# Deferring the last block of each Strassen-style product into the next product, interleaving the token-selection rounds, and rebalancing the SBUF pools

A Trainium2 kernel in Tile, reviewed for correctness before it was run.

## The reference

~~~python
import numpy as np
import jax
import jax.numpy as jnp
def _softmax(x, axis=-1):
    return jax.nn.softmax(x, axis=axis)
def _gelu(x):
    return jax.nn.gelu(x, approximate=True)
def _silu(x):
    return jax.nn.silu(x)
def _sigmoid(x):
    return jax.nn.sigmoid(x)
def _layernorm(x, axis=-1, eps=1e-05):
    m = jnp.mean(x, axis=axis, keepdims=True)
    v = jnp.var(x, axis=axis, keepdims=True)
    return (x - m) / jnp.sqrt(v + eps)
def _scatter_add(tgt, idx, src, axis=0):
    return tgt.at[idx].add(src)
def _segment_sum(src, seg, n):
    return jax.ops.segment_sum(src, seg, n)
kernel_name = 'mk_prb_d1_jaxref_r2_31404b'
def setup_inputs(seed: int=0):
    np.random.seed(seed)
    _w = jnp.asarray
    def _L0_attn_setup():
        import jax, jax.numpy as jnp
        import numpy as np
        D_MODEL = 1024
        NHEAD = 16
        LN_EPS = 1e-05
        key = jax.random.key(seed)
        ks = jax.random.split(key, 6)
        scale = 1.0 / np.sqrt(D_MODEL)
        return {'x': jax.random.normal(ks[0], (4, 2048, D_MODEL), dtype=jnp.float32), 'Wq': jax.random.normal(ks[1], (D_MODEL, D_MODEL), dtype=jnp.float32) * scale, 'Wv': jax.random.normal(ks[2], (D_MODEL, D_MODEL), dtype=jnp.float32) * scale, 'Wg': jax.random.normal(ks[3], (D_MODEL, D_MODEL), dtype=jnp.float32) * scale, 'Wo': jax.random.normal(ks[4], (D_MODEL, D_MODEL), dtype=jnp.float32) * scale, 'beta': jnp.full((NHEAD,), -0.2, dtype=jnp.float32), 'ln_g': jnp.ones((D_MODEL,), dtype=jnp.float32), 'ln_b': jnp.zeros((D_MODEL,), dtype=jnp.float32)}
    _L0_attn_in = _L0_attn_setup()
    def _L0_ffn_setup():
        import jax, jax.numpy as jnp
        import numpy as np
        B, S, D = (1, 512, 1024)
        E, K, F = (64, 8, 384)
        C = 128
        def _moe(x, router_w, w1, v1, w2):
            T = x.shape[0]
            logits = x @ router_w.T
            probs = jax.nn.softmax(logits, axis=-1)
            wts, idx = jax.lax.top_k(probs, K)
            wts = wts / jnp.sum(wts, axis=-1, keepdims=True)
            R = T * K
            e_flat = idx.reshape(-1)
            tok = jnp.arange(R) // K
            order = jnp.argsort(e_flat)
            e_s, tok_s = (e_flat[order], tok[order])
            w_s = wts.reshape(-1)[order]
            counts = jnp.bincount(e_flat, length=E)
            starts = jnp.cumsum(counts) - counts
            pos = jnp.arange(R) - starts[e_s]
            valid = pos < C
            pos_c = jnp.minimum(pos, C - 1)
            xg = jnp.zeros((E, C, D), x.dtype).at[e_s, pos_c].add(jnp.where(valid[:, None], x[tok_s], 0.0))
            h = jax.nn.silu(jnp.einsum('ecd,efd->ecf', xg, w1)) * jnp.einsum('ecd,efd->ecf', xg, v1)
            y = jnp.einsum('ecf,efd->ecd', h, w2)
            yr = y[e_s, pos_c] * jnp.where(valid, w_s, 0.0)[:, None]
            return jnp.zeros((T, D), x.dtype).at[tok_s].add(yr)
        key = jax.random.key(seed)
        k0, k1, k2, k3, k4 = jax.random.split(key, 5)
        return {'hidden_states': jax.random.normal(k0, (B, S, D), jnp.float32), 'router_w': jax.random.normal(k1, (E, D), jnp.float32) * 0.02, 'w1': jax.random.normal(k2, (E, F, D), jnp.float32) * 0.02, 'v1': jax.random.normal(k3, (E, F, D), jnp.float32) * 0.02, 'w2': jax.random.normal(k4, (E, F, D), jnp.float32) * 0.02}
    _L0_ffn_in = _L0_ffn_setup()
    _d = {'L0_attn_x': _L0_attn_in['x'], 'L0_attn_Wq': _L0_attn_in['Wq'], 'L0_attn_Wv': _L0_attn_in['Wv'], 'L0_attn_Wg': _L0_attn_in['Wg'], 'L0_attn_Wo': _L0_attn_in['Wo'], 'L0_attn_beta': _L0_attn_in['beta'], 'L0_attn_ln_g': _L0_attn_in['ln_g'], 'L0_attn_ln_b': _L0_attn_in['ln_b'], 'L0_ffn_router_w': _L0_ffn_in['router_w'], 'L0_ffn_w1': _L0_ffn_in['w1'], 'L0_ffn_v1': _L0_ffn_in['v1'], 'L0_ffn_w2': _L0_ffn_in['w2']}
    _x0 = _d['L0_attn_x']
    _d['L0_attn_x'] = jax.random.normal(jax.random.fold_in(jax.random.key(seed), 1), (4, 1024, 1024), dtype=_x0.dtype)
    del _x0
    return _d
def reference(L0_attn_x, L0_attn_Wq, L0_attn_Wv, L0_attn_Wg, L0_attn_Wo, L0_attn_beta, L0_attn_ln_g, L0_attn_ln_b, L0_ffn_router_w, L0_ffn_w1, L0_ffn_v1, L0_ffn_w2):
    def _L0_attn_ref(x, Wq, Wv, Wg, Wo, beta, ln_g, ln_b):
        import jax, jax.numpy as jnp
        import numpy as np
        D_MODEL = 1024
        NHEAD = 16
        LN_EPS = 1e-05
        B, S, D = x.shape
        H = NHEAD
        Dh = D // H
        q = (x @ Wq).reshape(B, S, H, Dh)
        v = (x @ Wv).reshape(B, S, H, Dh)
        lam = jax.nn.sigmoid(beta)[None, :, None]
        v_t = jnp.moveaxis(v, 1, 0)
        def step(prev, vt):
            new = lam * prev + vt
            return (new, new)
        _, rest = jax.lax.scan(step, v_t[0], v_t[1:])
        states = jnp.concatenate([v_t[:1], rest], axis=0)
        states = jnp.moveaxis(states, 0, 1)
        y = (q * states).reshape(B, S, D)
        mu = jnp.mean(y, axis=-1, keepdims=True)
        var = jnp.var(y, axis=-1, keepdims=True)
        y = (y - mu) * jax.lax.rsqrt(var + LN_EPS) * ln_g + ln_b
        gate = jax.nn.silu(x @ Wg)
        y = y * gate
        return y @ Wo
    def _L0_ffn_ref(hidden_states, router_w, w1, v1, w2):
        import jax, jax.numpy as jnp
        import numpy as np
        B, S, D = (1, 512, 1024)
        E, K, F = (64, 8, 384)
        C = 128
        def _moe(x, router_w, w1, v1, w2):
            T = x.shape[0]
            logits = x @ router_w.T
            probs = jax.nn.softmax(logits, axis=-1)
            wts, idx = jax.lax.top_k(probs, K)
            wts = wts / jnp.sum(wts, axis=-1, keepdims=True)
            R = T * K
            e_flat = idx.reshape(-1)
            tok = jnp.arange(R) // K
            order = jnp.argsort(e_flat)
            e_s, tok_s = (e_flat[order], tok[order])
            w_s = wts.reshape(-1)[order]
            counts = jnp.bincount(e_flat, length=E)
            starts = jnp.cumsum(counts) - counts
            pos = jnp.arange(R) - starts[e_s]
            valid = pos < C
            pos_c = jnp.minimum(pos, C - 1)
            xg = jnp.zeros((E, C, D), x.dtype).at[e_s, pos_c].add(jnp.where(valid[:, None], x[tok_s], 0.0))
            h = jax.nn.silu(jnp.einsum('ecd,efd->ecf', xg, w1)) * jnp.einsum('ecd,efd->ecf', xg, v1)
            y = jnp.einsum('ecf,efd->ecd', h, w2)
            yr = y[e_s, pos_c] * jnp.where(valid, w_s, 0.0)[:, None]
            return jnp.zeros((T, D), x.dtype).at[tok_s].add(yr)
        b, s, d = hidden_states.shape
        x = hidden_states.transpose(1, 0, 2).reshape(s * b, d)
        out = _moe(x, router_w, w1, v1, w2)
        return out.reshape(s, b, d).transpose(1, 0, 2)
    x = L0_attn_x
    xn = _layernorm(x, axis=-1)
    x = x + _L0_attn_ref(xn, L0_attn_Wq, L0_attn_Wv, L0_attn_Wg, L0_attn_Wo, L0_attn_beta, L0_attn_ln_g, L0_attn_ln_b) + _L0_ffn_ref(xn, L0_ffn_router_w, L0_ffn_w1, L0_ffn_v1, L0_ffn_w2)
    return x
_drawn_inputs = setup_inputs
def setup_inputs(seed=0):
    import zlib
    import numpy as np
    out = dict(_drawn_inputs(seed))
    spreads = {'L0_attn_beta': (-0.20000000298023224, 0.6),
     'L0_attn_ln_g': (1.0, 0.2),
     'L0_attn_ln_b': (0.0, 0.1)}
    factors = {'L0_ffn_router_w': 3.898, 'L0_ffn_w1': 3.554, 'L0_ffn_v1': 3.427, 'L0_ffn_w2': 3.444}
    for name, (base, spread) in spreads.items():
        noise = np.random.default_rng([zlib.crc32(name.encode()), seed]).standard_normal(out[name].shape)
        drawn = base * np.exp(spread * noise) if base else spread * noise
        out[name] = jnp.asarray(drawn.astype(out[name].dtype))
    for name, factor in factors.items():
        out[name] = (out[name] * factor).astype(out[name].dtype)
    return out
~~~

## The kernel before

This version passed the check below.

~~~python
from contextlib import ExitStack
import concourse.bass as bass
import concourse.tile as tile
from concourse import mybir
from concourse._compat import with_exitstack
from concourse.masks import make_identity
F32 = mybir.dt.float32
I32 = mybir.dt.int32
AF = mybir.ActivationFunctionType
ALU = mybir.AluOpType
AX = mybir.AxisListType
PSUM = bass.MemoryType.PSUM
DRAM = bass.MemoryType.DRAM
P = 128
B, S, D = 4, 1024, 1024
NTOK = B * S
KD = D // P
KH = KD // 2
SH = S // 2
NM = SH // P
E, K, F, C = 64, 8, 384, 128
KF = F // P
ROW = D + E
NROW = NTOK + C
EPS = 1e-5
EXP_MIN = -87.3
TAKEN = -1.0e30
NSLOT = 7
BLOCKS = ((0, 0), (1, 0), (1, 1), (0, 1))
def left_sums(eng, t):
    eng.tensor_tensor(t[:, 4], t[:, 3], t[:, 2], ALU.add)
    eng.tensor_tensor(t[:, 5], t[:, 4], t[:, 0], ALU.subtract)
    eng.tensor_tensor(t[:, 3], t[:, 0], t[:, 3], ALU.subtract)
    eng.tensor_tensor(t[:, 6], t[:, 1], t[:, 5], ALU.subtract)
def right_sums(eng, blocks, new):
    t3 = blocks["T3"] = new("T3")
    eng.tensor_tensor(t3, blocks["B22"], blocks["B12"], ALU.subtract)
    t1 = blocks["T1"] = blocks.pop("B12")
    eng.tensor_tensor(t1, t1, blocks["B11"], ALU.subtract)
    t2 = blocks["T2"] = new("T2")
    eng.tensor_tensor(t2, blocks["B22"], t1, ALU.subtract)
    t4 = blocks["T4"] = new("T4")
    eng.tensor_tensor(t4, blocks["B21"], t2, ALU.subtract)
def product(nc, psum, pool, lhs, blocks, c11, c12, c22, name):
    def acc(ps, slot, right, start, stop):
        for k in range(KH):
            nc.tensor.matmul(
                ps,
                lhsT=lhs[:, slot, k, :],
                rhs=blocks[right][:, k, :],
                start=start and k == 0,
                stop=stop and k == KH - 1,
                skip_group_check=True,
            )
    def copied(ps, part):
        t = pool.tile([P, SH], F32, tag="sc", name=f"sc{part}_{name}")
        nc.scalar.copy(t, ps)
        return t
    a = psum.tile([P, SH], F32, tag="a", name=f"pa_{name}")
    acc(a, 0, "B11", True, True)
    s1 = copied(a, 1)
    b = psum.tile([P, SH], F32, tag="b", name=f"pb_{name}")
    acc(b, 1, "B21", True, True)
    nc.vector.tensor_tensor(c11, b, s1, ALU.add)
    c = psum.tile([P, SH], F32, tag="c", name=f"pc_{name}")
    acc(c, 4, "T1", True, True)
    s5 = copied(c, 5)
    acc(a, 5, "T2", False, True)
    s2 = copied(a, 2)
    acc(c, 6, "B22", False, True)
    nc.vector.tensor_tensor(c12, c, s2, ALU.add)
    acc(a, 3, "T3", False, True)
    nc.vector.tensor_tensor(c22, a, s5, ALU.add)
    acc(a, 2, "T4", False, True)
    return a
@with_exitstack
def kernel_body(
    ctx: ExitStack,
    tc: tile.TileContext,
    x: bass.AP,
    wq: bass.AP,
    wv: bass.AP,
    wg: bass.AP,
    wo: bass.AP,
    beta: bass.AP,
    ln_g: bass.AP,
    ln_b: bass.AP,
    router: bass.AP,
    w1: bass.AP,
    v1: bass.AP,
    w2: bass.AP,
    out: bass.AP,
):
    nc = tc.nc
    const = ctx.enter_context(tc.tile_pool(name="const", bufs=1))
    dram = ctx.enter_context(tc.tile_pool(name="dram", bufs=1, space=DRAM))
    rows = dram.tile([NROW, ROW], F32, name="rows")
    gated = dram.tile([B, NM, P, 4, KH, P], F32, name="gated")
    wsum = dram.tile([3, NM, P, NSLOT, KH, P], F32, name="wsum")
    ident = const.tile([P, P], F32, name="ident")
    make_identity(nc, ident)
    idx = const.tile([P, E], I32, name="idx")
    attn_and_routing(
        tc, const, ident, rows, gated, wsum, idx, x, (wv, wq, wg), beta, ln_g, ln_b, router, out
    )
    experts_and_output(tc, ident, rows, gated, idx, wo, w1, v1, w2, out)
@with_exitstack
def attn_and_routing(
    ctx, tc, const, ident, rows, gated, wsum, idx, x, wvqg, beta, ln_g, ln_b, router, out
):
    nc = tc.nc
    xpool = ctx.enter_context(tc.tile_pool(name="x", bufs=4))
    quarter = ctx.enter_context(tc.tile_pool(name="quarter", bufs=8))
    wpool = ctx.enter_context(tc.tile_pool(name="attn_w", bufs=2))
    one = ctx.enter_context(tc.tile_pool(name="one", bufs=1))
    line = ctx.enter_context(tc.tile_pool(name="line", bufs=5))
    scratch = ctx.enter_context(tc.tile_pool(name="scratch", bufs=4))
    small = ctx.enter_context(tc.tile_pool(name="small", bufs=2))
    ps_p = ctx.enter_context(tc.tile_pool(name="ps_p", bufs=2, space=PSUM))
    ps_t = ctx.enter_context(tc.tile_pool(name="ps_t", bufs=1, space=PSUM))
    ps_r = ctx.enter_context(tc.tile_pool(name="ps_r", bufs=1, space=PSUM))
    lam = one.tile([P, KD], F32, name="lam")
    nc.scalar.dma_start(out=lam, in_=beta)
    nc.scalar.activation(lam, lam, AF.Sigmoid)
    g_sb = one.tile([P, KD], F32, name="g_sb")
    nc.scalar.dma_start(out=g_sb, in_=ln_g)
    b_sb = one.tile([P, KD], F32, name="b_sb")
    nc.scalar.dma_start(out=b_sb, in_=ln_b)
    r_sb = one.tile([P, KD, E], F32, name="r_sb")
    nc.scalar.dma_start(out=r_sb, in_=router)
    eps = one.tile([P, 1], F32, name="eps")
    nc.gpsimd.memset(eps, EPS)
    mean_w = one.tile([P, P], F32, name="mean_w")
    nc.gpsimd.memset(mean_w, 1.0 / D)
    zero = line.tile([P, D], F32, tag="line", name="zero")
    nc.vector.memset(zero, 0.0)
    nc.gpsimd.dma_start(out=rows[NTOK:NROW, 0:D], in_=zero)
    nc.gpsimd.dma_start(out=rows[NTOK:NROW, D:ROW], in_=zero[:, 0:E])
    nc.gpsimd.dma_start(out=out[NTOK:NROW, :], in_=zero)
    key_i = line.tile([E, S], I32, tag="line", name="key_i")
    nc.gpsimd.iota(key_i, pattern=[[-B, S]], base=0, channel_multiplier=0)
    key0 = one.tile([E, S], F32, name="key0")
    nc.vector.tensor_copy(key0, key_i)
    best = one.tile([E, C], F32, name="best")
    nc.vector.memset(best, 0.0)
    quarters = {}
    sels = {}
    def prep(b, h):
        blocks = quarters.setdefault(b, {})
        xs = []
        mv = small.tile([P, NM, 2], F32, tag="mv", name=f"mv_{b}_{h}")
        for j in range(NM):
            t = xpool.tile([P, D], F32, tag="x", name=f"x_{b}_{h}_{j}")
            r0 = b * S + h * SH + j * P
            nc.sync.dma_start(out=t, in_=x[r0 : r0 + P, :])
            st = small.tile([P, 2, 6], F32, tag="st", name=f"st_{b}_{h}_{j}")
            for i in range(2):
                nc.vector.bn_stats(st[:, i, :], t[:, i * 512 : (i + 1) * 512])
            nc.vector.bn_aggr(mv[:, j, :], st)
            xs.append(t)
        rs = small.tile([P, NM], F32, tag="rs", name=f"rs_{b}_{h}")
        nc.scalar.activation(rs, mv[:, :, 1], AF.Sqrt, bias=eps)
        nc.vector.reciprocal(rs, rs)
        for i in range(2):
            blocks[f"B{i + 1}{h + 1}"] = quarter.tile(
                [P, KH, SH], F32, tag="quarter", name=f"xT_{b}_{h}_{i}"
            )
        for j, t in enumerate(xs):
            nc.vector.tensor_scalar(
                t, t, mv[:, j, 0:1], rs[:, j : j + 1], ALU.subtract, ALU.mult
            )
            r0 = b * S + h * SH + j * P
            nc.gpsimd.dma_start(out=rows[r0 : r0 + P, 0:D], in_=t)
            for i in range(2):
                pt = ps_t.tile([P, KH, P], F32, tag="t", name=f"pt_{b}_{h}_{j}_{i}")
                for k in range(KH):
                    c = i * KH + k
                    nc.tensor.transpose(pt[:, k, :], t[:, c * P : (c + 1) * P], ident)
                nc.scalar.copy(blocks[f"B{i + 1}{h + 1}"][:, :, j * P : (j + 1) * P], pt)
    def route(b, h):
        blocks = quarters[b]
        lg = ps_r.tile([P, NM, E], F32, tag="r", name=f"lg_{b}_{h}")
        for i in range(2):
            for j in range(NM):
                for k in range(KH):
                    nc.tensor.matmul(
                        lg[:, j, :],
                        lhsT=blocks[f"B{i + 1}{h + 1}"][:, k, j * P : (j + 1) * P],
                        rhs=r_sb[:, i * KH + k, :],
                        start=(i == 0 and j == 0 and k == 0),
                        stop=(i == 1 and j == NM - 1 and k == KH - 1),
                        skip_group_check=True,
                    )
        wide = [P, NM, E]
        mx = small.tile([P, NM], F32, tag="mx", name=f"mx_{b}_{h}")
        nc.vector.tensor_reduce(mx, lg, AX.X, ALU.max)
        sh = small.tile(wide, F32, tag="sh", name=f"sh_{b}_{h}")
        nc.vector.tensor_tensor(sh, lg, mx.unsqueeze(2).to_broadcast(wide), ALU.subtract)
        nc.vector.tensor_scalar(sh, sh, EXP_MIN, None, ALU.max)
        sel = small.tile(wide, F32, tag="sel", name=f"sel_{b}_{h}")
        for j in range(NM):
            top = small.tile([P, K], F32, tag="top", name=f"top_{b}_{h}_{j}")
            nc.vector.max(top, sh[:, j, :])
            nc.vector.match_replace(sel[:, j, :], top, sh[:, j, :], TAKEN)
        nc.vector.tensor_tensor(sel, sel, sh, ALU.is_lt)
        nc.scalar.activation(sh, sh, AF.Exp)
        nc.vector.tensor_tensor(sh, sh, sel, ALU.mult)
        sm = small.tile([P, NM], F32, tag="sm", name=f"sm_{b}_{h}")
        nc.vector.tensor_reduce(sm, sh, AX.X, ALU.add)
        nc.vector.reciprocal(sm, sm)
        nc.vector.tensor_tensor(sh, sh, sm.unsqueeze(2).to_broadcast(wide), ALU.mult)
        r0 = b * S + h * SH
        nc.gpsimd.dma_start(
            out=rows[r0 : r0 + SH, D:ROW].rearrange("(j p) e -> p j e", p=P), in_=sh
        )
        sels[b, h] = sel
    def take(b):
        cur = one.tile([E, C + S], F32, tag="cur", name=f"cur_{b}")
        for h in range(2):
            sT = ps_r.tile([E, SH], F32, tag="r", name=f"sT_{b}_{h}")
            for j in range(NM):
                nc.tensor.transpose(
                    sT[:, j * P : (j + 1) * P], sels[b, h][:, j, :], ident
                )
            cols = slice(h * SH, (h + 1) * SH)
            nc.vector.scalar_tensor_tensor(
                cur[:, C + h * SH : C + (h + 1) * SH],
                key0[:, cols],
                float(NTOK - b),
                sT,
                ALU.add,
                ALU.mult,
            )
        nc.vector.tensor_copy(cur[:, 0:C], best)
        for r in range(C // 8):
            eight = best[:, r * 8 : r * 8 + 8]
            nc.vector.max(eight, cur)
            if r < C // 8 - 1:
                nc.vector.match_replace(cur, eight, cur, 0.0)
    def sums(b):
        right_sums(
            nc.vector,
            quarters[b],
            lambda n: quarter.tile([P, KH, SH], F32, tag="quarter", name=f"x{n}_{b}"),
        )
    def load_block(to, w, i, c0, n):
        nc.sync.dma_start(
            out=to,
            in_=w[i * SH : (i + 1) * SH, c0 : c0 + n].rearrange("(k p) n -> p k n", p=P),
        )
    def weights(b, w, m):
        t = wpool.tile([P, NSLOT, KH, P], F32, tag="w", name=f"w_{b}_{w}_{m}")
        if b == 0:
            for slot, (i, o) in enumerate(BLOCKS):
                load_block(t[:, slot], wvqg[w], i, o * SH + m * P, P)
            left_sums(nc.gpsimd, t)
            nc.sync.dma_start(out=wsum[w, m], in_=t)
        else:
            nc.sync.dma_start(out=t, in_=wsum[w, m])
        return t
    H0, H1 = slice(0, SH), slice(SH, S)
    def states(b, m):
        lo = line.tile([P, S], F32, tag="line", name=f"lo_{b}_{m}")
        hi = line.tile([P, S], F32, tag="line", name=f"hi_{b}_{m}")
        c21 = product(
            nc, ps_p, scratch, weights(b, 0, m), quarters[b],
            lo[:, H0], lo[:, H1], hi[:, H1], f"v_{b}_{m}",
        )
        def scan(to, of, c, initial):
            decay = lam[:, c : c + 1].to_broadcast([P, to.shape[-1]])
            nc.vector.tensor_tensor_scan(to, decay, of, initial, ALU.mult, ALU.add)
        scan(lo, lo, m, 0.0)
        scan(hi[:, H0], c21, m + KH, 0.0)
        scan(hi[:, H1], hi[:, H1], m + KH, hi[:, SH - 1 : SH])
        return lo, hi
    for h in range(2):
        prep(0, h)
        route(0, h)
    sums(0)
    for b in range(B):
        nc.sync.dma_start(out=out[b * S : (b + 1) * S, :], in_=x[b * S : (b + 1) * S, :])
        y = one.tile([P, KD, S], F32, tag="y", name=f"y_{b}")
        shift = one.tile([P, S], F32, tag="shift", name=f"shift_{b}")
        sum1 = one.tile([P, S], F32, tag="sum1", name=f"sum1_{b}")
        sum2 = one.tile([P, S], F32, tag="sum2", name=f"sum2_{b}")
        def all_channels(t, h, name):
            ps = ps_r.tile([P, SH], F32, tag="r", name=name)
            nc.tensor.matmul(
                ps, lhsT=mean_w, rhs=t[:, h * SH : (h + 1) * SH], start=True, stop=True
            )
            return ps
        for m in range(NM):
            lo, hi = states(b, m)
            c21 = product(
                nc, ps_p, scratch, weights(b, 1, m), quarters[b],
                y[:, m, H0], y[:, m, H1], y[:, m + KH, H1], f"q_{b}_{m}",
            )
            nc.vector.tensor_tensor(y[:, m + KH, H0], c21, hi[:, H0], ALU.mult)
            nc.vector.tensor_tensor(y[:, m, :], y[:, m, :], lo, ALU.mult)
            nc.vector.tensor_tensor(y[:, m + KH, H1], y[:, m + KH, H1], hi[:, H1], ALU.mult)
            if m == 0:
                nc.gpsimd.tensor_tensor(sum1, y[:, 0, :], y[:, KH, :], ALU.add)
                for h, cols in enumerate((H0, H1)):
                    ps = all_channels(sum1, h, f"sh_{b}_{h}")
                    nc.scalar.activation(shift[:, cols], ps, AF.Copy, scale=float(NM))
            for i, c in enumerate((m, m + KH)):
                nc.vector.tensor_tensor(y[:, c, :], y[:, c, :], shift, ALU.subtract)
                sq = line.tile([P, S], F32, tag="line", name=f"sq_{b}_{c}")
                if m == 0 and i == 0:
                    nc.scalar.activation(sum2, y[:, c, :], AF.Square)
                    continue
                nc.scalar.activation(sq, y[:, c, :], AF.Square)
                nc.gpsimd.tensor_tensor(sum2, sum2, sq, ALU.add)
                nc.gpsimd.tensor_tensor(
                    sum1, y[:, 0, :] if m == 0 else sum1, y[:, c, :], ALU.add
                )
            if m == 0 and b + 1 < B:
                prep(b + 1, 0)
                route(b + 1, 0)
        mean = one.tile([P, S], F32, tag="shift", name=f"mean_{b}")
        rstd = one.tile([P, S], F32, tag="rstd", name=f"rstd_{b}")
        for h, cols in enumerate((H0, H1)):
            ps = all_channels(sum1, h, f"mean_{b}_{h}")
            nc.scalar.copy(mean[:, cols], ps)
        nc.scalar.activation(rstd, mean, AF.Square)
        for h, cols in enumerate((H0, H1)):
            ps = all_channels(sum2, h, f"var_{b}_{h}")
            nc.vector.tensor_tensor(rstd[:, cols], ps, rstd[:, cols], ALU.subtract)
        nc.scalar.activation(rstd, rstd, AF.Sqrt, bias=eps)
        nc.vector.reciprocal(rstd, rstd)
        for m in range(NM):
            if m == NM - 1 and b + 1 < B:
                prep(b + 1, 1)
                route(b + 1, 1)
                sums(b + 1)
            lo = line.tile([P, S], F32, tag="line", name=f"glo_{b}_{m}")
            hi = line.tile([P, S], F32, tag="line", name=f"ghi_{b}_{m}")
            c21 = product(
                nc, ps_p, scratch, weights(b, 2, m), quarters[b],
                lo[:, H0], lo[:, H1], hi[:, H1], f"g_{b}_{m}",
            )
            nc.scalar.activation(hi[:, H0], c21, AF.Silu)
            nc.scalar.activation(lo, lo, AF.Silu)
            nc.scalar.activation(hi[:, H1], hi[:, H1], AF.Silu)
            for i, (c, gate) in enumerate(((m, lo), (m + KH, hi))):
                yc = y[:, c, :]
                nc.vector.tensor_tensor(yc, yc, mean, ALU.subtract)
                nc.vector.scalar_tensor_tensor(
                    yc, yc, g_sb[:, c : c + 1], rstd, ALU.mult, ALU.mult
                )
                nc.vector.scalar_tensor_tensor(
                    yc, yc, b_sb[:, c : c + 1], gate, ALU.add, ALU.mult
                )
                for h in range(2):
                    slot = (0, 1)[i] if h == 0 else (3, 2)[i]
                    nc.gpsimd.dma_start(
                        out=gated[b, :, :, slot, m, :].rearrange("u p j -> p u j"),
                        in_=yc[:, h * SH : (h + 1) * SH].rearrange("p (u j) -> p u j", u=NM),
                    )
        take(b)
    kT = ps_r.tile([P, E], F32, tag="r", name="kT")
    nc.tensor.transpose(kT, best, ident[0:E, 0:E])
    spare_i = small.tile([P, 1], I32, tag="spare_i", name="spare_i")
    nc.gpsimd.iota(spare_i, pattern=[[0, 1]], base=NTOK - NTOK // B, channel_multiplier=1)
    spare = small.tile([P, 1], F32, tag="spare", name="spare")
    nc.vector.tensor_copy(spare, spare_i)
    t_i = small.tile([P, E], I32, tag="t_i", name="t_i")
    nc.vector.tensor_scalar(t_i, kT, -1.0, float(NTOK), ALU.mult, ALU.add)
    b_i = small.tile([P, E], I32, tag="b_i", name="b_i")
    nc.vector.tensor_scalar(b_i, t_i, B - 1, 10, ALU.bitwise_and, ALU.logical_shift_left)
    s_i = small.tile([P, E], I32, tag="s_i", name="s_i")
    nc.vector.tensor_scalar(s_i, t_i, 2, None, ALU.logical_shift_right)
    r_f = small.tile([P, E], F32, tag="r_f", name="r_f")
    nc.vector.tensor_tensor(r_f, b_i, s_i, ALU.add)
    empty = small.tile([P, E], F32, tag="empty", name="empty")
    nc.vector.tensor_scalar(empty, kT, 0.0, spare, ALU.is_equal, ALU.mult)
    nc.vector.tensor_tensor(idx, r_f, empty, ALU.add)
@with_exitstack
def experts_and_output(ctx, tc, ident, rows, gated, idx, wo, w1, v1, w2, out):
    nc = tc.nc
    wpool = ctx.enter_context(tc.tile_pool(name="exp_w", bufs=6))
    opool = ctx.enter_context(tc.tile_pool(name="out_w", bufs=1))
    ypool = ctx.enter_context(tc.tile_pool(name="gated", bufs=2))
    xpool = ctx.enter_context(tc.tile_pool(name="xg", bufs=2))
    work = ctx.enter_context(tc.tile_pool(name="work", bufs=2))
    scratch = ctx.enter_context(tc.tile_pool(name="o_scratch", bufs=4))
    ps_p = ctx.enter_context(tc.tile_pool(name="ps_o", bufs=1, space=PSUM))
    ps_t = ctx.enter_context(tc.tile_pool(name="ps_et", bufs=1, space=PSUM))
    ps_h = ctx.enter_context(tc.tile_pool(name="ps_eh", bufs=1, space=PSUM))
    ps_y = ctx.enter_context(tc.tile_pool(name="ps_ey", bufs=2, space=PSUM))
    def load(e):
        ts = []
        for n, w in (("w1", w1), ("v1", v1), ("w2", w2)):
            t = wpool.tile([P, KD * F], F32, tag="w", name=f"{n}_{e}")
            nc.sync.dma_start(out=t, in_=w[e])
            ts.append(t)
        return [
            t.rearrange("p (k f) -> p k f", k=k) for t, k in zip(ts, (KD, KD, KF))
        ]
    def gather(e):
        xg = xpool.tile([P, ROW], F32, tag="xg", name=f"xg_{e}")
        nc.gpsimd.indirect_dma_start(
            out=xg,
            out_offset=None,
            in_=rows,
            in_offset=bass.IndirectOffsetOnAxis(ap=idx[:, e : e + 1], axis=0),
        )
        wt = work.tile([P, 1], F32, tag="wt", name=f"wt_{e}")
        nc.gpsimd.tensor_copy(wt, xg[:, D + e : D + e + 1])
        return xg, wt
    def turned(e, xg):
        xT = work.tile([P, KD, P], F32, tag="xgT", name=f"xgT_{e}")
        for h in range(2):
            pt = ps_t.tile([P, 4, P], F32, tag="t", name=f"ept_{e}_{h}")
            for q in range(4):
                k = h * 4 + q
                nc.tensor.transpose(pt[:, q, :], xg[:, k * P : (k + 1) * P], ident)
            nc.scalar.copy(xT[:, h * 4 : h * 4 + 4, :], pt)
        return xT
    def hidden(e, xT, t1, tv):
        ph = []
        for n, w in enumerate((t1, tv)):
            ps = ps_h.tile([P, F], F32, tag=f"h{n}", name=f"h{n}_{e}")
            for k in range(KD):
                nc.tensor.matmul(
                    ps, lhsT=xT[:, k, :], rhs=w[:, k, :], start=(k == 0), stop=(k == KD - 1)
                )
            ph.append(ps)
        act = work.tile([P, F], F32, tag="act", name=f"act_{e}")
        nc.scalar.activation(act, ph[0], AF.Silu)
        nc.vector.tensor_tensor(act, act, ph[1], ALU.mult)
        return act
    def output(e, wt, act, t2):
        hT = work.tile([P, KF, P], F32, tag="hT", name=f"hT_{e}")
        pt = ps_t.tile([P, KF, P], F32, tag="t", name=f"hpt_{e}")
        for j in range(KF):
            nc.tensor.transpose(pt[:, j, :], act[:, j * P : (j + 1) * P], ident)
        nc.vector.tensor_copy(hT, pt)
        ys = xpool.tile([P, D], F32, tag="ys", name=f"ys_{e}")
        for h in range(2):
            cols = slice(h * 512, (h + 1) * 512)
            ps = ps_y.tile([P, 512], F32, tag="y", name=f"y_{e}_{h}")
            for j in range(KF):
                nc.tensor.matmul(
                    ps, lhsT=hT[:, j, :], rhs=t2[:, j, cols], start=(j == 0), stop=(j == KF - 1)
                )
            nc.vector.tensor_scalar(ys[:, cols], ps, wt, None, ALU.mult)
        nc.gpsimd.indirect_dma_start(
            out=out,
            out_offset=bass.IndirectOffsetOnAxis(ap=idx[:, e : e + 1], axis=0),
            in_=ys,
            in_offset=None,
            compute_op=ALU.add,
        )
    wo_b = {}
    def wo_block(name):
        return opool.tile([P, KH, SH], F32, tag=f"wo_{name}", name=f"wo_{name}")
    def load_block(to, w, i, c0, n):
        nc.sync.dma_start(
            out=to,
            in_=w[i * SH : (i + 1) * SH, c0 : c0 + n].rearrange("(k p) n -> p k n", p=P),
        )
    def load_wo():
        for name, (i, o) in zip(("B11", "B21", "B22", "B12"), BLOCKS):
            wo_b[name] = wo_block(name)
            load_block(wo_b[name], wo, i, o * SH, SH)
        right_sums(nc.vector, wo_b, wo_block)
    def load_gated(u):
        t = ypool.tile([P, NSLOT, KH, P], F32, tag="gated", name=f"gated_{u}")
        nc.sync.dma_start(out=t[:, 0:4], in_=gated[u // NM, u % NM])
        return t
    def project(u, t):
        b, m = u // NM, u % NM
        left_sums(nc.vector, t)
        lo = xpool.tile([P, D], F32, tag="o", name=f"olo_{u}")
        hi = xpool.tile([P, D], F32, tag="o", name=f"ohi_{u}")
        c21 = product(
            nc, ps_p, scratch, t, wo_b, lo[:, 0:SH], lo[:, SH:D], hi[:, SH:D], f"o_{u}"
        )
        nc.scalar.copy(hi[:, 0:SH], c21)
        for h, o in enumerate((lo, hi)):
            r0 = b * S + h * SH + m * P
            nc.gpsimd.dma_start(out=out[r0 : r0 + P, :], in_=o, accum_op=ALU.add)
    loaded, gathered = {}, {}
    def fetch(e):
        if e < E:
            loaded[e], gathered[e] = load(e), gather(e)
    units = B * NM
    per = E // units
    fetch(0)
    load_wo()
    y_next = load_gated(0)
    fetch(1)
    turn = turned(0, gathered[0][0])
    before = None
    for e in range(E):
        act = hidden(e, turn, loaded[e][0], loaded[e][1])
        fetch(e + 2)
        if e + 1 < E:
            turn = turned(e + 1, gathered[e + 1][0])
        if before is not None:
            output(*before)
        before = (e, gathered.pop(e)[1], act, loaded.pop(e)[2])
        if e % per == per - 1:
            u = e // per
            t, y_next = y_next, load_gated(u + 1) if u + 1 < units else None
            project(u, t)
    output(*before)
def kernel(**inputs):
    import numpy as np
    import concourse.bacc as bacc
    from concourse.bass_utils import run_bass_kernel_spmd
    a = {name: np.asarray(v) for name, v in inputs.items()}
    def channels(v):
        return v.reshape(KD, P).T
    def up(w):
        return w.reshape(E, F, KD, P).transpose(0, 3, 2, 1).reshape(E, P, KD * F)
    beta = a["L0_attn_beta"]
    given = {
        "x": a["L0_attn_x"].reshape(NTOK, D),
        "wq": a["L0_attn_Wq"],
        "wv": a["L0_attn_Wv"],
        "wg": a["L0_attn_Wg"],
        "wo": a["L0_attn_Wo"],
        "beta": channels(np.repeat(beta, D // beta.shape[0])),
        "ln_g": channels(a["L0_attn_ln_g"]),
        "ln_b": channels(a["L0_attn_ln_b"]),
        "router": a["L0_ffn_router_w"].reshape(E, KD, P).transpose(2, 1, 0),
        "w1": up(a["L0_ffn_w1"]),
        "v1": up(a["L0_ffn_v1"]),
        "w2": a["L0_ffn_w2"].reshape(E, KF, P, D).transpose(0, 2, 1, 3).reshape(E, P, KF * D),
    }
    nc = bacc.Bacc("TRN2", target_bir_lowering=False, num_devices=1)
    arrays, args = {}, []
    for name, v in given.items():
        v = np.ascontiguousarray(v)
        arrays[f"in_{name}_dram"] = v
        args.append(
            nc.dram_tensor(
                f"in_{name}_dram", v.shape, mybir.dt.from_np(v.dtype), kind="ExternalInput"
            ).ap()
        )
    args.append(nc.dram_tensor("out_0_dram", (NROW, D), F32, kind="ExternalOutput").ap())
    with tile.TileContext(nc) as tc:
        kernel_body(tc, *args)
    r = run_bass_kernel_spmd(nc, [arrays], core_ids=[0])
    return r.results[0]["out_0_dram"][0:NTOK].reshape(B, S, D)
~~~

## The change

Each product used to finish its fourth output block at once, so the tensor engine sat behind vector and scalar work on the same bank. `product` now returns a `rest` closure holding the last accumulation and the consumer `then`. The next product calls it after issuing its own first two accumulations, across batch rows too. Expert selection `take` becomes a generator advanced between products, the prefetch of the next row moves to `m == 1`, and `quarter` grows to nine buffers, paid for by folding small tiles into other pools.

~~~diff
--- before.py
+++ after.py
@@ -40,9 +40,9 @@
     t2 = blocks["T2"] = new("T2")
     eng.tensor_tensor(t2, blocks["B22"], t1, ALU.subtract)
     t4 = blocks["T4"] = new("T4")
     eng.tensor_tensor(t4, blocks["B21"], t2, ALU.subtract)
-def product(nc, psum, pool, lhs, blocks, c11, c12, c22, name):
+def product(nc, psum, pool, lhs, blocks, c11, c12, c22, then, before, name):
     def acc(ps, slot, right, start, stop):
         for k in range(KH):
             nc.tensor.matmul(
                 ps,
@@ -60,8 +60,10 @@
     acc(a, 0, "B11", True, True)
     s1 = copied(a, 1)
     b = psum.tile([P, SH], F32, tag="b", name=f"pb_{name}")
     acc(b, 1, "B21", True, True)
+    if before is not None:
+        before()
     nc.vector.tensor_tensor(c11, b, s1, ALU.add)
     c = psum.tile([P, SH], F32, tag="c", name=f"pc_{name}")
     acc(c, 4, "T1", True, True)
     s5 = copied(c, 5)
@@ -70,10 +72,12 @@
     acc(c, 6, "B22", False, True)
     nc.vector.tensor_tensor(c12, c, s2, ALU.add)
     acc(a, 3, "T3", False, True)
     nc.vector.tensor_tensor(c22, a, s5, ALU.add)
-    acc(a, 2, "T4", False, True)
-    return a
+    def rest():
+        acc(a, 2, "T4", False, True)
+        then(a)
+    return rest
 @with_exitstack
 def kernel_body(
     ctx: ExitStack,
     tc: tile.TileContext,
@@ -109,9 +113,9 @@
     ctx, tc, const, ident, rows, gated, wsum, idx, x, wvqg, beta, ln_g, ln_b, router, out
 ):
     nc = tc.nc
     xpool = ctx.enter_context(tc.tile_pool(name="x", bufs=4))
-    quarter = ctx.enter_context(tc.tile_pool(name="quarter", bufs=8))
+    quarter = ctx.enter_context(tc.tile_pool(name="quarter", bufs=9))
     wpool = ctx.enter_context(tc.tile_pool(name="attn_w", bufs=2))
     one = ctx.enter_context(tc.tile_pool(name="one", bufs=1))
     line = ctx.enter_context(tc.tile_pool(name="line", bufs=5))
     scratch = ctx.enter_context(tc.tile_pool(name="scratch", bufs=4))
@@ -193,9 +197,9 @@
                     )
         wide = [P, NM, E]
         mx = small.tile([P, NM], F32, tag="mx", name=f"mx_{b}_{h}")
         nc.vector.tensor_reduce(mx, lg, AX.X, ALU.max)
-        sh = small.tile(wide, F32, tag="sh", name=f"sh_{b}_{h}")
+        sh = one.tile(wide, F32, tag="sh", name=f"sh_{b}_{h}")
         nc.vector.tensor_tensor(sh, lg, mx.unsqueeze(2).to_broadcast(wide), ALU.subtract)
         nc.vector.tensor_scalar(sh, sh, EXP_MIN, None, ALU.max)
         sel = small.tile(wide, F32, tag="sel", name=f"sel_{b}_{h}")
         for j in range(NM):
@@ -236,8 +240,10 @@
             eight = best[:, r * 8 : r * 8 + 8]
             nc.vector.max(eight, cur)
             if r < C // 8 - 1:
                 nc.vector.match_replace(cur, eight, cur, 0.0)
+            if r % 2 == 1:
+                yield
     def sums(b):
         right_sums(
             nc.vector,
             quarters[b],
@@ -258,27 +264,16 @@
         else:
             nc.sync.dma_start(out=t, in_=wsum[w, m])
         return t
     H0, H1 = slice(0, SH), slice(SH, S)
-    def states(b, m):
-        lo = line.tile([P, S], F32, tag="line", name=f"lo_{b}_{m}")
-        hi = line.tile([P, S], F32, tag="line", name=f"hi_{b}_{m}")
-        c21 = product(
-            nc, ps_p, scratch, weights(b, 0, m), quarters[b],
-            lo[:, H0], lo[:, H1], hi[:, H1], f"v_{b}_{m}",
-        )
-        def scan(to, of, c, initial):
-            decay = lam[:, c : c + 1].to_broadcast([P, to.shape[-1]])
-            nc.vector.tensor_tensor_scan(to, decay, of, initial, ALU.mult, ALU.add)
-        scan(lo, lo, m, 0.0)
-        scan(hi[:, H0], c21, m + KH, 0.0)
-        scan(hi[:, H1], hi[:, H1], m + KH, hi[:, SH - 1 : SH])
-        return lo, hi
+    def scan(to, of, c, initial):
+        decay = lam[:, c : c + 1].to_broadcast([P, to.shape[-1]])
+        nc.vector.tensor_tensor_scan(to, decay, of, initial, ALU.mult, ALU.add)
     for h in range(2):
         prep(0, h)
         route(0, h)
     sums(0)
-    for b in range(B):
+    def batch_row(b, left):
         nc.sync.dma_start(out=out[b * S : (b + 1) * S, :], in_=x[b * S : (b + 1) * S, :])
         y = one.tile([P, KD, S], F32, tag="y", name=f"y_{b}")
         shift = one.tile([P, S], F32, tag="shift", name=f"shift_{b}")
         sum1 = one.tile([P, S], F32, tag="sum1", name=f"sum1_{b}")
@@ -288,36 +283,82 @@
             nc.tensor.matmul(
                 ps, lhsT=mean_w, rhs=t[:, h * SH : (h + 1) * SH], start=True, stop=True
             )
             return ps
+        def states(m, left):
+            lo = line.tile([P, S], F32, tag="line", name=f"lo_{b}_{m}")
+            hi = line.tile([P, S], F32, tag="line", name=f"hi_{b}_{m}")
+            def then(c21):
+                scan(lo, lo, m, 0.0)
+                scan(hi[:, H0], c21, m + KH, 0.0)
+                scan(hi[:, H1], hi[:, H1], m + KH, hi[:, SH - 1 : SH])
+            left = product(
+                nc, ps_p, scratch, weights(b, 0, m), quarters[b],
+                lo[:, H0], lo[:, H1], hi[:, H1], then, left, f"v_{b}_{m}",
+            )
+            return lo, hi, left
+        def queries(m, lo, hi, left):
+            def then(c21):
+                nc.vector.tensor_tensor(y[:, m + KH, H0], c21, hi[:, H0], ALU.mult)
+                nc.vector.tensor_tensor(y[:, m, :], y[:, m, :], lo, ALU.mult)
+                nc.vector.tensor_tensor(y[:, m + KH, H1], y[:, m + KH, H1], hi[:, H1], ALU.mult)
+                if m == 0:
+                    nc.gpsimd.tensor_tensor(sum1, y[:, 0, :], y[:, KH, :], ALU.add)
+                    for h, cols in enumerate((H0, H1)):
+                        ps = all_channels(sum1, h, f"sh_{b}_{h}")
+                        nc.scalar.activation(shift[:, cols], ps, AF.Copy, scale=float(NM))
+                for i, c in enumerate((m, m + KH)):
+                    nc.vector.tensor_tensor(y[:, c, :], y[:, c, :], shift, ALU.subtract)
+                    if m == 0 and i == 0:
+                        nc.scalar.activation(sum2, y[:, c, :], AF.Square)
+                        continue
+                    sq = line.tile([P, S], F32, tag="line", name=f"sq_{b}_{c}")
+                    nc.scalar.activation(sq, y[:, c, :], AF.Square)
+                    nc.gpsimd.tensor_tensor(sum2, sum2, sq, ALU.add)
+                    nc.gpsimd.tensor_tensor(
+                        sum1, y[:, 0, :] if m == 0 else sum1, y[:, c, :], ALU.add
+                    )
+            return product(
+                nc, ps_p, scratch, weights(b, 1, m), quarters[b],
+                y[:, m, H0], y[:, m, H1], y[:, m + KH, H1], then, left, f"q_{b}_{m}",
+            )
+        def gates(m, left):
+            lo = line.tile([P, S], F32, tag="line", name=f"glo_{b}_{m}")
+            hi = line.tile([P, S], F32, tag="line", name=f"ghi_{b}_{m}")
+            def then(c21):
+                nc.scalar.activation(hi[:, H0], c21, AF.Silu)
+                nc.scalar.activation(lo, lo, AF.Silu)
+                nc.scalar.activation(hi[:, H1], hi[:, H1], AF.Silu)
+                for i, (c, gate) in enumerate(((m, lo), (m + KH, hi))):
+                    yc = y[:, c, :]
+                    nc.vector.tensor_tensor(yc, yc, mean, ALU.subtract)
+                    nc.vector.scalar_tensor_tensor(
+                        yc, yc, g_sb[:, c : c + 1], rstd, ALU.mult, ALU.mult
+                    )
+                    nc.vector.scalar_tensor_tensor(
+                        yc, yc, b_sb[:, c : c + 1], gate, ALU.add, ALU.mult
+                    )
+                    for h in range(2):
+                        slot = (0, 1)[i] if h == 0 else (3, 2)[i]
+                        nc.gpsimd.dma_start(
+                            out=gated[b, :, :, slot, m, :].rearrange("u p j -> p u j"),
+                            in_=yc[:, h * SH : (h + 1) * SH].rearrange("p (u j) -> p u j", u=NM),
+                        )
+            return product(
+                nc, ps_p, scratch, weights(b, 2, m), quarters[b],
+                lo[:, H0], lo[:, H1], hi[:, H1], then, left, f"g_{b}_{m}",
+            )
+        taking = take(b)
         for m in range(NM):
-            lo, hi = states(b, m)
-            c21 = product(
-                nc, ps_p, scratch, weights(b, 1, m), quarters[b],
-                y[:, m, H0], y[:, m, H1], y[:, m + KH, H1], f"q_{b}_{m}",
-            )
-            nc.vector.tensor_tensor(y[:, m + KH, H0], c21, hi[:, H0], ALU.mult)
-            nc.vector.tensor_tensor(y[:, m, :], y[:, m, :], lo, ALU.mult)
-            nc.vector.tensor_tensor(y[:, m + KH, H1], y[:, m + KH, H1], hi[:, H1], ALU.mult)
-            if m == 0:
-                nc.gpsimd.tensor_tensor(sum1, y[:, 0, :], y[:, KH, :], ALU.add)
-                for h, cols in enumerate((H0, H1)):
-                    ps = all_channels(sum1, h, f"sh_{b}_{h}")
-                    nc.scalar.activation(shift[:, cols], ps, AF.Copy, scale=float(NM))
-            for i, c in enumerate((m, m + KH)):
-                nc.vector.tensor_tensor(y[:, c, :], y[:, c, :], shift, ALU.subtract)
-                sq = line.tile([P, S], F32, tag="line", name=f"sq_{b}_{c}")
-                if m == 0 and i == 0:
-                    nc.scalar.activation(sum2, y[:, c, :], AF.Square)
-                    continue
-                nc.scalar.activation(sq, y[:, c, :], AF.Square)
-                nc.gpsimd.tensor_tensor(sum2, sum2, sq, ALU.add)
-                nc.gpsimd.tensor_tensor(
-                    sum1, y[:, 0, :] if m == 0 else sum1, y[:, c, :], ALU.add
-                )
-            if m == 0 and b + 1 < B:
+            lo, hi, left = states(m, left)
+            next(taking)
+            left = queries(m, lo, hi, left)
+            next(taking)
+            if m == 1 and b + 1 < B:
                 prep(b + 1, 0)
                 route(b + 1, 0)
+        left()
+        left = None
         mean = one.tile([P, S], F32, tag="shift", name=f"mean_{b}")
         rstd = one.tile([P, S], F32, tag="rstd", name=f"rstd_{b}")
         for h, cols in enumerate((H0, H1)):
             ps = all_channels(sum1, h, f"mean_{b}_{h}")
@@ -332,48 +373,29 @@
             if m == NM - 1 and b + 1 < B:
                 prep(b + 1, 1)
                 route(b + 1, 1)
                 sums(b + 1)
-            lo = line.tile([P, S], F32, tag="line", name=f"glo_{b}_{m}")
-            hi = line.tile([P, S], F32, tag="line", name=f"ghi_{b}_{m}")
-            c21 = product(
-                nc, ps_p, scratch, weights(b, 2, m), quarters[b],
-                lo[:, H0], lo[:, H1], hi[:, H1], f"g_{b}_{m}",
-            )
-            nc.scalar.activation(hi[:, H0], c21, AF.Silu)
-            nc.scalar.activation(lo, lo, AF.Silu)
-            nc.scalar.activation(hi[:, H1], hi[:, H1], AF.Silu)
-            for i, (c, gate) in enumerate(((m, lo), (m + KH, hi))):
-                yc = y[:, c, :]
-                nc.vector.tensor_tensor(yc, yc, mean, ALU.subtract)
-                nc.vector.scalar_tensor_tensor(
-                    yc, yc, g_sb[:, c : c + 1], rstd, ALU.mult, ALU.mult
-                )
-                nc.vector.scalar_tensor_tensor(
-                    yc, yc, b_sb[:, c : c + 1], gate, ALU.add, ALU.mult
-                )
-                for h in range(2):
-                    slot = (0, 1)[i] if h == 0 else (3, 2)[i]
-                    nc.gpsimd.dma_start(
-                        out=gated[b, :, :, slot, m, :].rearrange("u p j -> p u j"),
-                        in_=yc[:, h * SH : (h + 1) * SH].rearrange("p (u j) -> p u j", u=NM),
-                    )
-        take(b)
+            left = gates(m, left)
+        return left
+    left = None
+    for b in range(B):
+        left = batch_row(b, left)
+    left()
     kT = ps_r.tile([P, E], F32, tag="r", name="kT")
     nc.tensor.transpose(kT, best, ident[0:E, 0:E])
-    spare_i = small.tile([P, 1], I32, tag="spare_i", name="spare_i")
+    spare_i = small.tile([P, 1], I32, tag="rs", name="spare_i")
     nc.gpsimd.iota(spare_i, pattern=[[0, 1]], base=NTOK - NTOK // B, channel_multiplier=1)
-    spare = small.tile([P, 1], F32, tag="spare", name="spare")
+    spare = small.tile([P, 1], F32, tag="mx", name="spare")
     nc.vector.tensor_copy(spare, spare_i)
-    t_i = small.tile([P, E], I32, tag="t_i", name="t_i")
+    t_i = line.tile([P, E], I32, tag="line", name="t_i")
     nc.vector.tensor_scalar(t_i, kT, -1.0, float(NTOK), ALU.mult, ALU.add)
-    b_i = small.tile([P, E], I32, tag="b_i", name="b_i")
+    b_i = line.tile([P, E], I32, tag="line", name="b_i")
     nc.vector.tensor_scalar(b_i, t_i, B - 1, 10, ALU.bitwise_and, ALU.logical_shift_left)
-    s_i = small.tile([P, E], I32, tag="s_i", name="s_i")
+    s_i = line.tile([P, E], I32, tag="line", name="s_i")
     nc.vector.tensor_scalar(s_i, t_i, 2, None, ALU.logical_shift_right)
-    r_f = small.tile([P, E], F32, tag="r_f", name="r_f")
+    r_f = line.tile([P, E], F32, tag="line", name="r_f")
     nc.vector.tensor_tensor(r_f, b_i, s_i, ALU.add)
-    empty = small.tile([P, E], F32, tag="empty", name="empty")
+    empty = line.tile([P, E], F32, tag="line", name="empty")
     nc.vector.tensor_scalar(empty, kT, 0.0, spare, ALU.is_equal, ALU.mult)
     nc.vector.tensor_tensor(idx, r_f, empty, ALU.add)
 @with_exitstack
 def experts_and_output(ctx, tc, ident, rows, gated, idx, wo, w1, v1, w2, out):
@@ -473,15 +495,16 @@
         b, m = u // NM, u % NM
         left_sums(nc.vector, t)
         lo = xpool.tile([P, D], F32, tag="o", name=f"olo_{u}")
         hi = xpool.tile([P, D], F32, tag="o", name=f"ohi_{u}")
-        c21 = product(
-            nc, ps_p, scratch, t, wo_b, lo[:, 0:SH], lo[:, SH:D], hi[:, SH:D], f"o_{u}"
-        )
-        nc.scalar.copy(hi[:, 0:SH], c21)
-        for h, o in enumerate((lo, hi)):
-            r0 = b * S + h * SH + m * P
-            nc.gpsimd.dma_start(out=out[r0 : r0 + P, :], in_=o, accum_op=ALU.add)
+        def then(c21):
+            nc.scalar.copy(hi[:, 0:SH], c21)
+            for h, o in enumerate((lo, hi)):
+                r0 = b * S + h * SH + m * P
+                nc.gpsimd.dma_start(out=out[r0 : r0 + P, :], in_=o, accum_op=ALU.add)
+        return product(
+            nc, ps_p, scratch, t, wo_b, lo[:, 0:SH], lo[:, SH:D], hi[:, SH:D], then, None, f"o_{u}"
+        )
     loaded, gathered = {}, {}
     def fetch(e):
         if e < E:
             loaded[e], gathered[e] = load(e), gather(e)
@@ -491,9 +514,9 @@
     load_wo()
     y_next = load_gated(0)
     fetch(1)
     turn = turned(0, gathered[0][0])
-    before = None
+    before = left = None
     for e in range(E):
         act = hidden(e, turn, loaded[e][0], loaded[e][1])
         fetch(e + 2)
         if e + 1 < E:
@@ -503,9 +526,13 @@
         before = (e, gathered.pop(e)[1], act, loaded.pop(e)[2])
         if e % per == per - 1:
             u = e // per
             t, y_next = y_next, load_gated(u + 1) if u + 1 < units else None
-            project(u, t)
+            left = project(u, t)
+        elif e % per == 0 and left is not None:
+            left()
+            left = None
+    left()
     output(*before)
 def kernel(**inputs):
     import numpy as np
     import concourse.bacc as bacc
~~~

## The check

The check is the build for the chip, then a run in the instruction-level simulator with its race detector on. The run must end, and the outputs must be finite and agree with the reference within bounds. The ways it can end:

A. it passes
B. a data race: two accesses to the same memory (SBUF, PSUM or DRAM) that nothing orders, a PSUM bank conflict among them
C. a semaphore race: a wait that different increments can meet, or an increment or clear that is not ordered with a wait and can change what the wait sees
D. deadlock or hang: instructions wait on each other for ever, whether the build finds the cycle, the simulator stops, or the run times out
E. NaN or inf turns up in an output or on the way
F. wrong values: finite, but they differ from the reference by more than the check allows
G. a read of memory that was never written or still holds another tile's data, or an access out of bounds
H. the build refuses the kernel: no space, an operand or instruction that the hardware rules do not allow, or a check of the builder such as low-precision accumulation
I. the chip stops the program with an error

## The review, before the run

**SBUF space (least trusted).** Bytes per partition in the attention phase, rounding tiles to 32 B:
- const 768, x 16384, attn_w 2×14336 = 28672, line 20480, scratch 8192.
- quarter 9×8192 = 73728.
- one 62080, including y 32768, four 4096 rows, cur 4608, key0 4096, r_sb 2048 and the moved `sh` 1024.
- small 2×1248 = 2496.

The sum is 212800. The Trainium skill's SBUF page gives about 208 KiB usable, or 212992. That leaves under 200 B. Coarser rounding or a larger hidden reservation would break it. The moves (`sh` to `one`, five index tiles to `line`, `spare` and `spare_i` to existing tags) recover just enough for the extra 8192, which looks like a fit to a known limit. The expert phase is unchanged in size.

**quarter slots.** A row keeps seven blocks live: B11, B21, B22, T1 (in B12's slot), T2, T3, T4. `prep(b + 1, 0)` adds two, making nine, which fits. `prep(b + 1, 1)` and `sums(b + 1)` need five more and are coded before `gates(3, left)`. The first accumulations of that product free B11 and B21, and the next ones free T1, T2, B22 and T3. None of them depends on the blocked prep. Only T4 stays live into the next row: T4 plus seven is eight, within nine.

**PSUM.** Tags a, b, c with `bufs=2` take six banks; `t` and `r` make eight. Product n holds a_n and a_{n-1}; a_{n-2} was released when product n-1 called `before()`. The late `acc(a, 2, "T4", False, True)` keeps its own bank, so another tile's `start` cannot clear its written bits. The addition order is unchanged, so the values are too. In the expert phase `a` has one buffer, but `left()` runs at `e % per == 0`, three trips before the next `project`. The last one runs after the loop.

**attn_w.** Two slots cover the current weights and those awaiting `rest`. The third load waits for the `rest` called in the preceding product, so there is no cycle.

**line, five slots.** In `queries.then`, lo, hi and two sq tiles make four. The next lo is first written by `c11`, which is coded after `before()`. Gates hold at most two pairs. The final t_i, b_i, s_i, r_f and empty need five at most.

**Single-buffer tiles across rows.** The previous row's y, mean and rstd are last read in `gates(3).then`, run inside `states(0)`. The new y is first written in `queries(0)`, and the new shift in `queries(0).then`. `left()` before `mean` finishes sum1, sum2 and shift. The closures hold the old call's y, mean and `m`, because `batch_row` and the helpers take them as locals or parameters.

**ps_r order.** sT_b, sh_b, lg(b+1,0), mean and var, lg(b+1,1), next sT. Each release needs only earlier work, except that of lg(b+1,1), which also needs the first accumulations of `gates(3)`, and these need no `r`. `sh` with one buffer makes lg wait for the previous store to `rows`, and that store does not need `r`.

**Generator.** Sixteen rounds yield at odd r, which is eight yields. Two `next(taking)` calls over four trips make eight. Round 15 runs before the eighth yield, so there is no `StopIteration` and `best` is complete before `kT`. Reading `sels[b, h]` early frees both `sel` slots before `route(b + 1, 0)`.

**Uninitialised reads.** hi[:, H0] and y[:, m + KH, H0] are written in `then` before any reader. In `project`, hi's first half is copied before the store.

**DRAM.** `gated` writes of the last row are traced by the final `left()`, before `load_gated`. Accumulating stores to `out` and the expert scatters are still traced one after another, so Tile still orders them.

**Shapes and dtypes.** The smaller I32 tiles fit the slots they share.

Chances: A 0.77, B 0.03, C 0.01, D 0.06, E 0.01, F 0.02, G 0.02, H 0.07, I 0.01.
Forecast: A.

## The result

The version passed the check. It also gave the right result on a Trainium2 chip.

## An earlier try

An earlier version of this change deadlocked:

~~~text
DeadlockException: Deadlock detected!
Tile sel_1_0_650 (needed by I-653, InstMatchReplace from kernel.py::208) is waiting for a slot of tag 'sel' of pool 'small' (bufs=2); all of that tag's slots are held by sel_0_0_247, sel_0_1_392.
Tile top_1_0_2_657 (needed by I-658, InstMax from kernel.py::207) is waiting for a slot of tag 'top' of pool 'small' (bufs=2); all of that tag's slots are held by top_1_0_0_651, top_1_0_1_654.
Tile sh_1_1_1362 (needed by I-1363, InstTensorTensor from kernel.py::202) is waiting for a slot of tag 'sh' of pool 'one' (bufs=1); all of that tag's slots are held by sh_1_0_647.
Tile sT_0_0_1459 (needed by I-1460, InstMatmult from kernel.py::226) is waiting for a slot of tag 'r' of pool 'ps_r' (bufs=1); all of that tag's slots are held by lg_1_1_1327.
Tile x_3_0_0_2615 (needed by I-2616, InstDMACopy from kernel.py::159) is waiting for a slot of tag 'x' of pool 'x' (bufs=4); all of that tag's slots are held by x_2_1_0_2254, x_2_1_1_2260, x_2_1_2_2266, x_2_1_3_2272.
Tile w_1_0_2_1863 (needed by I-1864, InstDMACopy from kernel.py::263) is waiting for a slot of tag 'w' of pool 'attn_w' (bufs=2); all of that tag's slots are held by w_1_0_1_1757, w_1_1_1_1816.
[cut]
~~~

From that version to this one:

~~~diff
--- before.py
+++ after.py
@@ -241,6 +241,8 @@
             nc.vector.max(eight, cur)
             if r < C // 8 - 1:
                 nc.vector.match_replace(cur, eight, cur, 0.0)
+            if r % 2 == 1:
+                yield
     def sums(b):
         right_sums(
             nc.vector,
@@ -270,8 +272,7 @@
         prep(0, h)
         route(0, h)
     sums(0)
-    left = None
-    for b in range(B):
+    def batch_row(b, left):
         nc.sync.dma_start(out=out[b * S : (b + 1) * S, :], in_=x[b * S : (b + 1) * S, :])
         y = one.tile([P, KD, S], F32, tag="y", name=f"y_{b}")
         shift = one.tile([P, S], F32, tag="shift", name=f"shift_{b}")
@@ -346,10 +347,13 @@
                 nc, ps_p, scratch, weights(b, 2, m), quarters[b],
                 lo[:, H0], lo[:, H1], hi[:, H1], then, left, f"g_{b}_{m}",
             )
+        taking = take(b)
         for m in range(NM):
             lo, hi, left = states(m, left)
+            next(taking)
             left = queries(m, lo, hi, left)
-            if m == 0 and b + 1 < B:
+            next(taking)
+            if m == 1 and b + 1 < B:
                 prep(b + 1, 0)
                 route(b + 1, 0)
         left()
@@ -371,7 +375,10 @@
                 route(b + 1, 1)
                 sums(b + 1)
             left = gates(m, left)
-        take(b)
+        return left
+    left = None
+    for b in range(B):
+        left = batch_row(b, left)
     left()
     kT = ps_r.tile([P, E], F32, tag="r", name="kT")
     nc.tensor.transpose(kT, best, ident[0:E, 0:E])
~~~

## Why

**The selection slots.** The earlier try settles this place. It had `take(b)` after the gate products, `sel` with two slots, `sh` with one and `r` with one.

In code order, `route(1, 0)` wants `sel_1_0`, but both slots are held by `sel_0_0` and `sel_0_1`. Their last readers are the transposes in `take(0)`, coded later. `route(1, 1)` stands between: `lg_1_1` takes the one `r` slot, and the subtraction that reads it must write `sh_1_1`. That slot is held by `sh_1_0`, whose remaining readers in `route(1, 0)` need `sel_1_0`. Last comes `sT_0_0` in `take(0)`, waiting for `r` behind `lg_1_1`. So sel waits for sT, sT for lg, lg for sh, and sh for sel. The `top`, `x` and `w` entries are consistent with being stuck behind it.

The version before the change also ran `take` last, but kept two `sh` slots in `small`. By reading, `lg_1_1` could then be drained.

This version runs the first `next(taking)` between `states` and `queries` of the first trip. It executes both groups of sT transposes. They precede `route(b + 1, 0)` in code, so both `sel` slots come free without `r` being held by a later lg.

The single `sh` slot helps pay for the ninth `quarter` buffer. By the review's count, the attention phase uses 212800 B per partition of about 208 KiB. A second `sh` slot adds 1024 and would exceed that. Not run.

**Late consumers across rows.** `rest` of `gates(3)` runs inside the next row's `states(0)`, or in the final `left()` for the last row. `def batch_row(b, left):` gives each row its own `b`, `y`, `mean` and `rstd`.

The earlier try had a plain `for b in range(B):`. By reading, the late `then` would have seen the next row's `b` and its `y`, which `queries` had not yet written. The deadlock stopped the build first, so that is not run.

**The open accumulation.** `acc(a, 2, "T4", False, True)` adds into `a` after the next product has begun. Each `[P, SH]` F32 tile is one 2 KiB bank, and the slot stays held until `then(a)` has read it. Another tile's `start` therefore falls in another bank. The Trainium skill's PSUM page says a clearing start in the same bank and quadrants would make the next accumulation overwrite, with no error.

With `bufs=2`, a_n and a_(n-1) fill the slots, because `before()` finishes the older product. In the expert phase `a` has one slot. `per` is 4, so `project` runs at e = 3, 7, …, 63. `left()` runs at e = 4, 8, …, 60 and once after the loop: sixteen each.

**Generator counts.** Sixteen rounds yielding at odd `r` make eight yields, and two `next` calls over four trips make eight. One call fewer would leave `best` short. One more would raise StopIteration while building.

**Row totals.** `left()` before `mean` completes `sum1` and `sum2`. Without it, the last channel blocks would be missing from the statistics.

**Not settled.** The early `take`, `batch_row` and the move to `m == 1` came together. By reading, the early `take` alone breaks the printed cycle. No run shows whether `m == 1` was needed, and the deadlock text is cut.

## On a chip

The result states that this version also gave the right output on a Trainium2 chip, so correctness there does not rest on the simulator alone. Nothing shown gives a time, so whether the deferred blocks keep the tensor engine busier is open.

## The review in hindsight

The forecast was right. The deciding step was "Reading `sels[b, h]` early frees both `sel` slots before `route(b + 1, 0)`", together with the `ps_r` order that puts sT ahead of `lg(b+1,0)`. The note that closures hold the old row's locals through `batch_row` was another necessary check.

One step was too short: "`sh` with one buffer makes lg wait for the previous store to `rows`, and that store does not need `r`." The store comes after the `sel` mask is applied to `sh`. It therefore needs a `sel` slot, which needs the previous row's sT transposes, which do need `r`. With sT coded after `lg_1_1`, that chain closes the cycle the earlier try hit. The review held both halves in separate paragraphs without joining them. The conclusion stands here because sT now comes first.

The place named as least trusted, SBUF space, was a fair choice at a counted margin of under 200 B. The build accepted it.

## What to carry to other kernels

When a tile's buffer count is cut to pay for space elsewhere, follow the whole chain behind the old tile's last reader through every other tag with few slots; one slot fewer in `sh` closed a loop through `sel` and a one-slot PSUM tag. A reader coded late holds its input's slots, so see whether it can move ahead of the first writer that needs one of them. When work is returned as a closure and run in a later trip, also check which trip's variables it will see.
